# A change to a kernel

A Trainium2 kernel in Tile for eight cores. Each change is traced through the code before it is run; then its result is given, and at the end why.

## The inputs

From the reference program:

~~~python
kernel_name = 'mk_adaln_d2_jaxref_r8_3ee3b4'
~~~

The reference program's inputs, by name, type and shape, before any split over the cores:

~~~text
L0_attn_x: bfloat16 [1, 2048, 256]
L0_attn_Wq: bfloat16 [256, 256]
L0_attn_bq: bfloat16 [256]
L0_attn_Wk: bfloat16 [256, 256]
L0_attn_bk: bfloat16 [256]
L0_attn_Wv: bfloat16 [256, 256]
L0_attn_bv: bfloat16 [256]
L0_ffn_router_w: bfloat16 [8, 256]
L0_ffn_gate_w: bfloat16 [8, 256, 176]
L0_ffn_up_w: bfloat16 [8, 256, 176]
L0_ffn_down_w: bfloat16 [8, 176, 256]
L0_ffn_s_gate_w: bfloat16 [256, 352]
L0_ffn_s_gate_b: bfloat16 [352]
L0_ffn_s_up_w: bfloat16 [256, 352]
L0_ffn_s_up_b: bfloat16 [352]
L0_ffn_s_down_w: bfloat16 [352, 256]
L0_ffn_s_down_b: bfloat16 [256]
L0_c: bfloat16 [1, 256]
L0_wmod: bfloat16 [256, 1536]
L1_attn_A_l: bfloat16 [32, 32]
L1_attn_r_l: bfloat16 [1]
L1_attn_B_l: bfloat16 [32, 32]
L1_attn_C_l: bfloat16 [32, 32]
L1_ffn_weight: bfloat16 [256, 256]
L1_ffn_bias: bfloat16 [256]
L1_c: bfloat16 [1, 256]
L1_wmod: bfloat16 [256, 1536]
~~~

## The kernel

This version passes the check below. Parts that the changes do not touch are left out, as marked.

~~~python
import numpy as np
import concourse.bass as bass
import concourse.tile as tile
from concourse import mybir
from concourse.libnrt import PhysicalAddress
from concourse.replica_groups import get_dma_mask_from_physical, logical_to_physical_core_id
F32 = mybir.dt.float32
BF = mybir.dt.bfloat16
ALU = mybir.AluOpType
ACT = mybir.ActivationFunctionType
AX = mybir.AxisListType
ET = mybir.EngineType
LIMIT = float((4 * 64) ** 2)
P = 128
CORES = [list(range(8))]
def input_shard_spec():
    return {"L0_attn_x": (None, ("core_a", "core_b", "hbm"), None)}
class K:
    def __init__(self, tc, ins, outs):
        self.tc, self.nc, self.ins, self.out = tc, tc.nc, ins, outs[0]
    def early_loads(self):
        nc, ins, w = self.nc, self.ins, self.w
        warm = self.warm = w.tile([P, 1], F32, name="warm")
        nc.vector.memset(warm[:], 0.0)
        self.xt = w.tile([P, 2, 256], BF, name="xt")
        nc.sync.dma_start(out=self.xt[:], in_=ins["L0_attn_x"][0].rearrange("(s p) f -> p s f", p=P))
        self.wmod = [w.tile([P, 2, 1536], BF, name=f"wmod{l}") for l in range(2)]
        self.wm = [ins[f"L{l}_wmod"].rearrange("(k p) f -> p k f", p=P) for l in range(2)]
        self.c = [w.tile([P, 2], BF, name=f"c{l}") for l in range(2)]
        nc.scalar.activation(out=warm[:], in_=warm[:], func=ACT.Exp)
        nc.sync.dma_start(out=self.c[0][:], in_=ins["L0_c"][0].rearrange("(k p) -> p k", p=P))
        nc.sync.dma_start(out=self.wmod[0][:, :, 0:512], in_=self.wm[0][:, :, 0:512])
        def wload(name, key):
            t = w.tile([P, 2, 256], BF, name=name)
            nc.sync.dma_start(out=t[:], in_=ins[key].rearrange("(k p) f -> p k f", p=P))
            return t
        def col(key):
            t = w.tile([P, 2], BF, name=key + "_c")
            nc.sync.dma_start(out=t[:], in_=ins[key].rearrange("(k p) -> p k", p=P))
            return t
        self.wk = wload("wk", "L0_attn_Wk")
        bk, bq = col("L0_attn_bk"), col("L0_attn_bq")
        self.wq = wload("wq", "L0_attn_Wq")
        self.wv = wload("wv", "L0_attn_Wv")
        self.mhalf = w.tile([P, 2], F32, name="mhalf")
        nc.gpsimd.memset(self.mhalf[:], -0.5)
        self.ones = w.tile([P, P], BF, name="ones")
        nc.gpsimd.memset(self.ones[:], 1.0)
        self.idb = w.tile([P, P], BF, name="idb")
        nc.gpsimd.affine_select(out=self.idb[:], in_=self.ones[:], pattern=[[1, P]], compare_op=ALU.is_equal, fill=0.0, base=0, channel_multiplier=-1)
        junk = self.op.tile([P, 512], F32, tag="O", name="junk")
        for _ in range(34):
            nc.tensor.matmul(out=junk[:, 0:128], lhsT=self.ones[:], rhs=self.ones[:], start=True, stop=True)
        d = w.tile([P, 2, 4], BF, name="m4d")
        nc.gpsimd.affine_select(out=d[:], in_=self.ones[:, 0:8].rearrange("p (a i) -> p a i", a=2), pattern=[[-64, 2], [-16, 4]], compare_op=ALU.is_ge, fill=0.0, base=0, channel_multiplier=1)
        e = w.tile([P, 2, 4], BF, name="m4e")
        nc.gpsimd.affine_select(out=e[:], in_=d[:], pattern=[[64, 2], [16, 4]], compare_op=ALU.is_ge, fill=0.0, base=15, channel_multiplier=-1)
        m4 = w.tile([P, 4], BF, name="m4s")
        nc.gpsimd.tensor_tensor(out=m4[:], in0=e[:, 0, :], in1=e[:, 1, :], op=ALU.add)
        self.m4 = w.tile([P, 4, P], BF, name="m4")
        nc.vector.tensor_copy(out=self.m4[:], in_=m4[:].unsqueeze(2).to_broadcast([P, 4, P]))
        self.vk = w.tile([P, 2, 273], BF, name="vk")
        nc.gpsimd.memset(self.vk[:], 1.0)
        self.vmine = self.vk[:, :, 0:272].rearrange("p t (h d) -> p t h d", h=16)
        hd = w.tile([P, 8], BF, name="hd0")
        nc.gpsimd.affine_select(out=hd[:], in_=self.ones[:, 0:8], pattern=[[-16, 8]], compare_op=ALU.is_ge, fill=0.0, base=0, channel_multiplier=1)
        self.heads = w.tile([P, 8], BF, name="heads")
        nc.gpsimd.affine_select(out=self.heads[:], in_=hd[:], pattern=[[16, 8]], compare_op=ALU.is_ge, fill=0.0, base=15, channel_multiplier=-1)
        self.bkb, self.bqb = bk, bq
    def mid_loads(self):
        nc, ins, w = self.nc, self.ins, self.w
        nc.sync.dma_start(out=self.wmod[0][:, :, 512:1536], in_=self.wm[0][:, :, 512:1536])
        self.bv_r = self.row("L0_attn_bv")
        nc.sync.dma_start(out=self.c[1][:], in_=ins["L1_c"][0].rearrange("(k p) -> p k", p=P))
        self.rw = w.tile([8, 256], BF, name="rw")
        nc.sync.dma_start(out=self.rw[:], in_=ins["L0_ffn_router_w"][:, :])
    def row(self, key, n=256):
        t = self.w.tile([P, n], BF, name=key + "_r")
        self.nc.sync.dma_start(out=t[:], in_=self.ins[key].rearrange("(o f) -> o f", o=1).to_broadcast([P, n]))
        return t
    def late_loads(self):
        nc, ins, w = self.nc, self.ins, self.w
        row = self.row
        nc.sync.dma_start(out=self.wmod[1][:], in_=self.wm[1])
        self.dw_load()
        self.abc = w.tile([32, 3, 32], BF, name="abc")
        for i, n in enumerate(("A", "B", "C")):
            nc.sync.dma_start(out=self.abc[:, i, :], in_=ins[f"L1_attn_{n}_l"][:, :])
        self.r_r = row("L1_attn_r_l", 1)
        self.fw = w.tile([P, 2, 256], BF, name="fw")
        nc.sync.dma_start(out=self.fw[:], in_=ins["L1_ffn_weight"].rearrange("(k p) f -> p k f", p=P))
        self.fb_r = row("L1_ffn_bias")
        self.sdb_r = row("L0_ffn_s_down_b")
        fl = np.zeros((8, P), np.float32)
        fl[0, 0:32] = 1.0
        fld = nc.inline_tensor(fl, name="flag_c")
        self.flag = w.tile([P, 1], F32, name="flag")
        nc.sync.dma_start(out=self.flag[:], in_=fld[bass.ds(self.pid, 1), :].rearrange("o p -> p o"))
        nc.sync.dma_start(out=self.gw[:, :, 1408:1760], in_=ins["L0_ffn_s_gate_w"].rearrange("(k p) i -> p k i", p=P))
        nc.sync.dma_start(out=self.uw[:, :, 1408:1760], in_=ins["L0_ffn_s_up_w"].rearrange("(k p) i -> p k i", p=P))
        nc.sync.dma_start(out=self.sb[0:1, 0, 0:352], in_=ins["L0_ffn_s_gate_b"].rearrange("(o f) -> o f", o=1))
        nc.sync.dma_start(out=self.sb[0:1, 1, 0:352], in_=ins["L0_ffn_s_up_b"].rearrange("(o f) -> o f", o=1))
        gw = ins["L0_ffn_gate_w"].rearrange("e (k p) i -> p k e i", p=P)
        uw = ins["L0_ffn_up_w"].rearrange("e (k p) i -> p k e i", p=P)
        for k in range(2):
            nc.sync.dma_start(out=self.gw[:, k, 0:1408].rearrange("p (e i) -> p e i", e=8), in_=gw[:, k])
            nc.sync.dma_start(out=self.uw[:, k, 0:1408].rearrange("p (e i) -> p e i", e=8), in_=uw[:, k])
    def dw_load(self):
        nc, ins = self.nc, self.ins
        nc.sync.dma_start(out=self.dw[:, 0:11, :], in_=ins["L0_ffn_down_w"].rearrange("e i f -> (e i) f").rearrange("(c p) f -> p c f", p=P))
        sd = ins["L0_ffn_s_down_w"]
        nc.sync.dma_start(out=self.dw[:, 11:13, :], in_=sd[0:256, :].rearrange("(c p) f -> p c f", p=P))
        nc.sync.dma_start(out=self.dw[0:96, 13, :], in_=sd[256:352, :])
    def pads(self):
        nc, w = self.nc, self.w
        self.gw = w.tile([P, 2, 1792], BF, name="gw")
        self.uw = w.tile([P, 2, 1792], BF, name="uw")
        self.dw = w.tile([P, 14, 256], BF, name="dw")
        self.sb = w.tile([P, 2, 384], BF, name="sbias")
        nc.gpsimd.memset(self.sb[:], 0.0)
        nc.gpsimd.memset(self.gw[:, :, 1760:1792], 0.0)
        nc.gpsimd.memset(self.uw[:, :, 1760:1792], 0.0)
        nc.gpsimd.memset(self.dw[96:128, 13, :], 0.0)
        self.idf = w.tile([P, P], F32, name="idf")
        nc.gpsimd.tensor_copy(out=self.idf[:], in_=self.idb[:])
        self.cb = w.tile([P, 14, P], BF, name="cb")
        nc.gpsimd.memset(self.cb[:, 11:14, :], 0.5)
    def mod_prep(self, l):
        nc, w = self.nc, self.w
        c = self.c[l]
        ch = w.tile([P, 2], F32, name=f"mc{l}")
        nc.gpsimd.tensor_scalar(out=ch[:], in0=c[:], scalar1=0.5, scalar2=None, op0=ALU.mult)
        th = w.tile([P, 2], F32, name=f"mt{l}")
        nc.scalar.activation(out=th[:], in_=c[:], func=ACT.Tanh, scale=0.5)
        yield
        s = w.tile([P, 2], F32, name=f"ms{l}")
        nc.vector.scalar_tensor_tensor(out=s[:], in0=th[:], scalar=1.0, in1=ch[:], op0=ALU.add, op1=ALU.mult)
        yield
        hl = w.tile([P, 2, 2], BF, name=f"mhl{l}")
        nc.vector.tensor_copy(out=hl[:, :, 0], in_=s[:])
        nc.vector.tensor_tensor(out=hl[:, :, 1], in0=s[:], in1=hl[:, :, 0], op=ALU.subtract)
        yield hl
    def mod_cols(self, l, hl, blocks, name):
        nc, w = self.nc, self.w
        n = len(blocks)
        ps = self.misc([P, n, 2, 2], F32)
        for i, b in enumerate(blocks):
            for f in range(2):
                for k in range(2):
                    nc.tensor.matmul(out=ps[:, i, f, :], lhsT=self.wmod[l][:, k, b * 256 + f * P: b * 256 + (f + 1) * P],
                                     rhs=hl[:, k, :], start=(k == 0), stop=(k == 1))
        o = w.tile([P, n, 2], F32, name=name)
        nc.vector.tensor_reduce(out=o[:], in_=ps[:], axis=AX.X, op=ALU.add)
        nc.vector.tensor_scalar(out=o[:, 1, :], in0=o[:, 1, :], scalar1=1.0, scalar2=None, op0=ALU.add)
        return o
    def mod_bcast(self, l, hl):
        nc, w = self.nc, self.w
        hb = w.tile([P, 2, 2, P], BF, name=f"mhb{l}")
        nc.gpsimd.tensor_copy(out=hb[:], in_=hl[:].unsqueeze(3).to_broadcast([P, 2, 2, P]))
        return hb
    def mod_row(self, l, hb, b, nm, lo=True):
        nc, w = self.nc, self.w
        ps = self.misc([P, 256], F32)
        o = w.tile([P, 256], F32, name=nm)
        self.rows[nm] = o
        js = (0, 1) if lo else (0,)
        for k in range(2):
            for j in js:
                self.cols += 256
                nc.tensor.matmul(out=ps[:], lhsT=hb[:, k, j, :], rhs=self.wmod[l][:, k, b * 256:(b + 1) * 256],
                                 start=(k == 0 and j == 0), stop=(k == 1 and j == js[-1]))
            if lo and k == 0:
                yield 1
        nc.vector.tensor_copy(out=o[:], in_=ps[:])
        yield 1
    def clamp_gate(self, t, name):
        nc, w = self.nc, self.w
        s = w.tile(list(t.shape), F32, name=name + "_s")
        nc.vector.tensor_scalar(out=s[:], in0=t, scalar1=0.0, scalar2=2.0, op0=ALU.is_ge, op1=ALU.mult)
        m = w.tile(list(t.shape), F32, name=name + "_m")
        nc.vector.scalar_tensor_tensor(out=m[:], in0=t, scalar=-1.0, in1=t, op0=ALU.mult, op1=ALU.max)
        nc.vector.tensor_scalar(out=m[:], in0=m[:], scalar1=0.25, scalar2=None, op0=ALU.max)
        o = w.tile(list(t.shape), F32, name=name)
        nc.vector.scalar_tensor_tensor(out=o[:], in0=s[:], scalar=-1.0, in1=m[:], op0=ALU.add, op1=ALU.mult)
        return o
    def stats(self, tiles, tag):
        nc, s = self.nc, self.s
        n = len(tiles)
        st = s.tile([P, n, 6], F32, tag=tag + "st", name=tag + "st")
        mv = s.tile([P, n, 2], F32, tag=tag + "mv", name=tag + "mv")
        for i in range(n):
            nc.vector.bn_stats(out=st[:, i, :], in_=tiles[i])
            nc.vector.bn_aggr(out=mv[:, i, :], in_=st[:, i, :])
        return mv, self.rstd(mv, n, tag)
    def rstd(self, mv, n, tag):
        nc, s = self.nc, self.s
        rs = s.tile([P, n], F32, tag=tag + "rs", name=tag + "rs")
        ve = s.tile([P, n], F32, tag=tag + "ve", name=tag + "ve")
        nc.vector.tensor_scalar(out=ve[:], in0=mv[:, :, 1], scalar1=1e-5, scalar2=None, op0=ALU.add)
        nc.gpsimd.tensor_tensor(out=rs[:], in0=ve[:], in1=self.mhalf[:, 0:n], op=ALU.pow)
        return rs
    def norm(self, out, in_, mv, rs, i):
        self.nc.vector.tensor_scalar(out=out, in0=in_, scalar1=mv[:, i, 0:1], scalar2=rs[:, i:i + 1], op0=ALU.subtract, op1=ALU.mult)
    def misc(self, shape, dt):
        return self.mp.tile(shape, dt, tag="m", name="misc")
    def big(self, shape, dt):
        return self.gp.tile(shape, dt, tag="g", name="big") if self.tail else self.sp.tile(shape, dt, tag="S", name="big")
    def prep(self):
        nc, s, w = self.nc, self.s, self.w
        self.xn = w.tile([P, 2, 256], BF, name="xn")
        mp = self.mod_prep(0)
        next(mp)
        st = s.tile([P, 2, 6], F32, tag="xst", name="xst")
        mv = s.tile([P, 2, 2], F32, tag="xmv", name="xmv")
        for i in range(2):
            nc.vector.bn_stats(out=st[:, i, :], in_=self.xt[:, i, :])
        for i in range(2):
            nc.vector.bn_aggr(out=mv[:, i, :], in_=st[:, i, :])
        next(mp)
        rs = self.rstd(mv, 2, "x")
        hl = next(mp)
        for i in range(2):
            self.norm(self.xn[:, i, :], self.xt[:, i, :], mv, rs, i)
        m0c = self.mod_cols(0, hl, [0, 1], "m0c")
        self.bk = w.tile([P, 2], F32, name="bkf")
        nc.gpsimd.tensor_copy(out=self.bk[:], in_=self.bkb[:])
        self.bq = w.tile([P, 2], F32, name="bqf")
        nc.gpsimd.tensor_copy(out=self.bq[:], in_=self.bqb[:])
        pt = [self.big([P, 256], BF) for _ in range(2)]
        for i in range(2):
            for c in range(2):
                nc.tensor.transpose(out=pt[c][:, i * P:(i + 1) * P], in_=self.xn[:, i, c * P:(c + 1) * P], identity=self.idb[:])
        hT = w.tile([P, 2, 256], BF, name="hT")
        nc.vector.tensor_scalar(out=hT[:, 0, :], in0=pt[0][:], scalar1=m0c[:, 1, 0:1], scalar2=m0c[:, 0, 0:1], op0=ALU.mult, op1=ALU.add)
        nc.scalar.activation(out=hT[:, 1, :], in_=pt[1][:], func=ACT.Identity, scale=m0c[:, 1, 1:2], bias=m0c[:, 0, 1:2])
        self.kmine = w.tile([P, 2, 2, P], BF, name="kmine")
        qt = w.tile([P, 2, 256], BF, name="qt")
        self.Q = [[w.tile([P, 4, P], BF, name=f"Q{T}{c}") for c in range(2)] for T in range(2)]
        def proj(ps, wt, fo):
            for k in range(2):
                nc.tensor.matmul(out=ps, lhsT=wt[:, k, fo * P:(fo + 1) * P], rhs=hT[:, k, :], start=(k == 0), stop=(k == 1))
        def expand(eng, T, c):
            eng.tensor_tensor(out=self.Q[T][c][:], in0=qt[:, c, T * P:(T + 1) * P].unsqueeze(1).to_broadcast([P, 4, P]),
                              in1=self.m4[:], op=ALU.mult)
        pk = [self.misc([P, 256], F32) for _ in range(2)]
        pq = [self.op.tile([P, 512], F32, tag="O", name="pq") for _ in range(2)]
        for fo in range(2):
            proj(pk[fo][:], self.wk, fo)
            proj(pq[fo][:, 0:256], self.wq, fo)
            nc.vector.tensor_scalar(out=self.kmine[:, :, fo, :], in0=pk[fo][:].rearrange("p (j t) -> p j t", j=2), scalar1=self.bk[:, fo:fo + 1], scalar2=None, op0=ALU.add)
            nc.scalar.activation(out=qt[:, fo, :], in_=pq[fo][:, 0:256], func=ACT.Identity, bias=self.bq[:, fo:fo + 1])
        expand(nc.vector, 1, 0)
        expand(nc.vector, 1, 1)
        def values():
            for t in range(2):
                pv = self.misc([P, 256], F32)
                for k in range(2):
                    nc.tensor.matmul(out=pv[:], lhsT=hT[:, k, t * P:(t + 1) * P], rhs=self.wv[:, k, :], start=(k == 0), stop=(k == 1))
                nc.vector.tensor_copy(out=self.vmine[:, t, :, 0:16], in_=pv[:].rearrange("p (h d) -> p h d", d=16))
        def norms(t, out):
            sq = s.tile([P, 2, 256], BF, tag="sq", name="sq")
            nc.vector.tensor_tensor(out=sq[:] if t is qt else sq[:].rearrange("p c (j t) -> p j c t", j=2), in0=t[:], in1=t[:], op=ALU.mult)
            yield
            ps = self.misc([8, 2, 256], F32)
            for c in range(2):
                nc.tensor.matmul(out=ps[:, c, :], lhsT=self.heads[:], rhs=sq[:, c, :], start=True, stop=True)
            nc.vector.tensor_reduce(out=out, in_=ps[:], axis=AX.X, op=ALU.max)
        def rest():
            g = norms(self.kmine, self.vk[0:8, :, 272])
            next(g)
            yield 1
            for _ in g:
                pass
            self.bcast(1, self.ev[:], self.vk[:].rearrange("p j d -> p (j d)"))
            expand(nc.vector, 0, 0)
            yield 1
            expand(nc.vector, 0, 1)
            self.own_slot()
            yield 1
            self.qm = w.tile([8, 2], F32, name="qmax")
            g = norms(qt, self.qm[:])
            next(g)
            yield 2
            for _ in g:
                pass
        self.values, self.rest = values, rest
        return hl
    def exchange(self):
        nc, w, tc = self.nc, self.w, self.tc
        self.ek = w.tile([P, 8, 512], BF, name="ek")
        self.ev = w.tile([P, 8, 546], BF, name="ev")
        self.every = w.tile([32, 8, 256], BF, name="every")
        self.evo = [w.tile([P, 8, 256], BF, name=f"evo{T}") for T in range(2)]
        self.ccx = tc.collective(replica_groups=CORES, shared_outs=[self.ek[:], self.ev[:], self.every[:], self.evo[0][:], self.evo[1][:]], sems=5)
        cc = self.cc = self.ccx.__enter__()
        self.bcast(0, self.ek[:], self.kmine[:].rearrange("p j c t -> p (j c t)"))
        self.values()
    def own_slot(self):
        nc = self.nc
        nc.sync.dma_start(out=self.ek[:, bass.ds(self.pid, 1), :], in_=self.ek[:, 7:8, :])
        nc.sync.dma_start(out=self.ev[:, bass.ds(self.pid, 1), :], in_=self.ev[:, 7:8, :])
    def kv(self, slot, j):
        if slot < 0:
            return (lambda c: self.kmine[:, j, c, :]), (lambda h: self.vmine[:, j, h, :])
        kk = self.ek[:, slot, :].rearrange("p (j c t) -> p j c t", j=2, c=2)
        vv = self.ev[:, slot, :].rearrange("p (j d) -> p j d", j=2)[:, :, 0:272].rearrange("p j (h d) -> p j h d", h=16)
        return (lambda c: kk[:, j, c, :]), (lambda h: vv[:, j, h, :])
    def scores(self, st):
        nc, T, c = self.nc, st["T"], st["c"]
        kf, st["vf"] = self.kv(st["slot"], st["j"])
        S = st["S"] = self.sp.tile([P, 8, P], F32, tag="S", name="S")
        for n in (2, 4) if self.idle else (4,):
            for i in range(2):
                rows = slice(64 * i, 64 * i + 64)
                nc.tensor.matmul(out=S[:, 4 * i:4 * i + n, :], lhsT=kf(c)[rows], rhs=self.Q[T][c][rows, 0:n, :], start=True, stop=True, skip_group_check=True)
    def exp(self, st):
        pe = st["pe"] = self.s.tile([P, 8, P], BF, tag="pexp", name="pexp", bufs=4)
        self.nc.scalar.activation(out=pe[:], in_=st["S"][:], func=ACT.Exp, scale=0.25)
    def av(self, st):
        nc, T, c = self.nc, st["T"], st["c"]
        if st["first"]:
            self.O[T] = self.op.tile([P, 512], F32, tag="O", name="O")
        O = self.O[T][:, 0:272].rearrange("p (h d) -> p h d", h=16)
        for i in range(8):
            nc.tensor.matmul(out=O[:, 8 * c + i, :], lhsT=st["pe"][:, i, :], rhs=st["vf"](8 * c + i),
                             start=(st["first"] and i == 0), stop=st["last"], skip_group_check=True)
        if st["last"]:
            self.finish_half(T, c)
            if c == 1 and st["done"] is not None:
                st["done"]()
    def pump(self):
        self.cols = 0
        for g in list(self.bg):
            if g[1] > 1:
                g[1] -= 1
                continue
            try:
                g[1] = next(g[0]) or 1
            except StopIteration:
                self.bg.remove(g)
        self.idle = self.cols < 200
    def attention(self, steps):
# ... lines 343 to 345 left out
        for i in range(n):
# ... lines 347 to 353 left out
            if i == self.late_at:
                self.bg.append([self.late, 1])
            nxt = steps[i + 1] if i + 1 < n else None
            if nxt:
                self.scores(nxt)
            if self.unsafe is not None and self.clean:
                self.guard([steps[i - 1]["pe"], steps[i]["pe"], nxt["S"]])
            if i > 0:
# ... lines 362 to 370 left out
    def bound(self):
        nc, s, w = self.nc, self.s, self.w
        km = s.tile([8, 2], F32, tag="km", name="km")
        nc.vector.tensor_reduce(out=km[:], in_=self.ev[0:8].rearrange("p r (c d) -> p c r d", c=2)[:, :, :, 272], axis=AX.X, op=ALU.max)
        nc.vector.tensor_tensor(out=km[:], in0=km[:], in1=self.vk[0:8, :, 272], op=ALU.max)
        nc.vector.tensor_tensor(out=km[:], in0=km[:], in1=self.qm[:], op=ALU.mult)
        kx = s.tile([8, 1], F32, tag="kx", name="kx")
# ... lines 378 to 381 left out
        mx = s.tile([1, 1], F32, tag="kmx", name="kmx")
        nc.vector.tensor_reduce(out=mx[:], in_=px[:], axis=AX.X, op=ALU.max)
        flag = w.tile([1, 1], mybir.dt.int32, name="unsafe")
        nc.vector.tensor_scalar(out=flag[:], in0=mx[:], scalar1=LIMIT, scalar2=None, op0=ALU.is_gt)
        yield 2
        self.unsafe = nc.values_load(flag[0:1, 0:1], min_val=0, max_val=1)
    def guard(self, pending):
        nc, s, w, tc = self.nc, self.s, self.w, self.tc
        rv, self.unsafe = self.unsafe, None
        with tc.If(rv > 0):
            nc.vector.tensor_copy(out=self.ek[:, 7, :], in_=self.kmine[:].rearrange("p j c t -> p (j c t)"))
            nc.vector.tensor_copy(out=self.ev[:, 7, :], in_=self.vk[:].rearrange("p j d -> p (j d)"))
            mx = w.tile([P, 2, 2, 2, 4, P], BF, name="gmx")
            acc = s.tile([P, 2, 272], F32, tag="hid", name="gacc")
# ... lines 396 to 400 left out
            def fetch(n):
                kc = s.tile([P, 2, P], BF, tag="uc2", name="gkc")
                nc.gpsimd.tensor_copy(out=kc[:], in_=ek[:, bass.ds(n, 1), :].rearrange("p o (c t) -> p (o c) t", c=2))
                return kc
            def scores(kc, T, c, g):
                S = self.misc([P, 4, P], F32)
                rows = slice(64 * g, 64 * g + 64)
                nc.tensor.matmul(out=S[:], lhsT=kc[rows, c, :], rhs=self.Q[T][c][rows, :, :], start=True, stop=True)
                return S
            with tc.For_i(0, 16) as n:
                kc = fetch(n)
                for T, c, g in combos:
                    S = scores(kc, T, c, g)
                    nc.vector.tensor_tensor(out=mx[:, T, c, g], in0=S[:], in1=mx[:, T, c, g], op=ALU.max)
            for T, c, g in combos:
                row = s.tile([1, 4, P], BF, tag="sg4", name="grow")
                nc.gpsimd.tensor_reduce(out=row[:], in_=mx[:, T, c, g], axis=AX.C, op=ALU.max)
                pb = self.misc([P, 4, P], F32)
                nc.tensor.matmul(out=pb[:], lhsT=self.ones[0:1, :], rhs=row[:], start=True, stop=True)
                nc.vector.tensor_copy(out=mx[:, T, c, g], in_=pb[:])
            with tc.For_i(0, 16) as n:
                kc = fetch(n)
                vc = s.tile([P, 16, 17], BF, tag="gvc", name="gvc", bufs=1)
                nc.gpsimd.tensor_copy(out=vc[:].rearrange("p h d -> p (h d)"), in_=ev[:, bass.ds(n, 1), 0:272].rearrange("p o d -> p (o d)"))
                for T, c, g in combos:
                    S = scores(kc, T, c, g)
                    pf = s.tile([P, 4, P], F32, tag="th4", name="gpf")
                    nc.vector.tensor_tensor(out=pf[:], in0=S[:], in1=mx[:, T, c, g], op=ALU.subtract)
                    pe = s.tile([P, 4, P], BF, tag="sg4", name="gpe")
# ... lines 430 to 432 left out
                    for i in range(4):
                        nc.tensor.matmul(out=po[:, i, :], lhsT=pe[:, i, :], rhs=vc[:, h + i, :], start=True, stop=True)
                    a = acc[:, T, 17 * h:17 * h + 68]
                    nc.vector.tensor_tensor(out=a, in0=a, in1=po[:].rearrange("p h d -> p (h d)"), op=ALU.add)
            for T in range(2):
                O = acc[:, T, :].rearrange("p (h d) -> p h d", h=16)
                rec = s.tile([P, 16], F32, tag="rec16", name="grec")
                nc.vector.reciprocal(out=rec[:], in_=O[:, :, 16])
                t = s.tile([P, 16, 16], F32, tag="att16", name="gatt")
                nc.vector.tensor_tensor(out=t[:], in0=O[:, :, 0:16], in1=rec[:].unsqueeze(2).to_broadcast([P, 16, 16]), op=ALU.mult)
                t2 = t[:].rearrange("p h d -> p (h d)")
                nc.vector.tensor_tensor(out=t2, in0=t2, in1=self.ga0[:], op=ALU.mult)
                nc.vector.tensor_tensor(out=self.base[T][:], in0=self.base[T][:], in1=t2, op=ALU.add)
                for c in range(2):
                    nc.vector.memset(self.Q[T][c][:], 0.0)
# ... lines 448 to 454 left out
    def a(self):
        next(self.first, None)
    def finish_half(self, T, c):
        nc, s, w = self.nc, self.s, self.w
        O = self.O[T][:, 0:272].rearrange("p (h d) -> p h d", h=16)
        if c == 0:
            self.x1[T] = w.tile([P, 256], F32, name=f"x1_{T}")
            self.st1[T] = w.tile([P, 2, 6], F32, name=f"st1_{T}")
        n = 8
        hs, fs = slice(8 * c, 8 * c + n), slice(P * c, P * c + 16 * n)
        rec = s.tile([P, n], F32, tag=f"rec{n}", name="rec")
        nc.vector.reciprocal(out=rec[:], in_=O[:, hs, 16])
        x1, st = self.x1[T], self.st1[T]
        def add(fs):
            nc.vector.tensor_tensor(out=x1[:, fs], in0=x1[:, fs], in1=self.base[T][:, fs], op=ALU.add)
        t = s.tile([P, n, 16], F32, tag=f"att{n}", name="att")
        nc.vector.tensor_tensor(out=t[:], in0=O[:, hs, 0:16], in1=rec[:].unsqueeze(2).to_broadcast([P, n, 16]), op=ALU.mult)
# ... lines 472 to 474 left out
    def ffn(self, T, tail):
# ... lines 476 to 478 left out
        mv = s.tile([P, 1, 2], F32, tag="fmv", name="fmv")
        nc.vector.bn_aggr(out=mv[:, 0, :], in_=self.st1[T][:])
        rs = self.rstd(mv, 1, "f")
        if tail:
            self.a()
        xn = s.tile([P, 256], F32, tag="fxn", name="fxn")
        self.norm(xn[:], x1[:], mv, rs, 0)
        x1s = w.tile([P, 256], F32, name=f"x1s_{T}")
        if not tail:
# ... lines 488 to 492 left out
        hf = s.tile([P, 2, P], F32, tag="hf", name="hf")
        hb = s.tile([P, 2, P], BF, tag="hb", name="hb")
# ... lines 495 to 511 left out
        hid = s.tile([P, 14, P], BF, tag="hid", name="hid")
        cn = s.tile([P, 8], F32, tag="cn", name="cn")
        cb = self.cb
        def logits():
            pl = self.misc([P, 8], F32)
            self.cols += 256
            for c in range(2):
                nc.tensor.matmul(out=pl[:], lhsT=hf[:, c, :], rhs=self.rT[:, c, :], start=(c == 0), stop=(c == 1))
            return pl
        def route(pl):
            lg = s.tile([P, 8], F32, tag="lg", name="lg")
            nc.vector.tensor_copy(out=lg[:], in_=pl[:])
            mx = s.tile([P, 8], F32, tag="mx", name="mx")
            nc.vector.max(out=mx[:], in_=lg[:])
            mid = s.tile([P, 1], F32, tag="mid", name="mid")
            nc.vector.tensor_scalar(out=mid[:], in0=mx[:, 0:1], scalar1=mx[:, 1:2], scalar2=-0.5, op0=ALU.add, op1=ALU.mult)
            mk = s.tile([P, 8], F32, tag="mk", name="mk")
            nc.vector.tensor_scalar(out=mk[:], in0=lg[:], scalar1=mx[:, 1:2], scalar2=0.5 if tail else 0.25, op0=ALU.is_ge, op1=ALU.mult)
            return lg, mid, mk
        def route2(lg, mid, mk, between=None):
            th = s.tile([P, 8], F32, tag="el", name="rth")
            nc.scalar.activation(out=th[:], in_=lg[:], func=ACT.Tanh, bias=mid[:, 0:1])
            if between:
                between()
            nc.vector.scalar_tensor_tensor(out=cn[:], in0=th[:], scalar=1.0, in1=mk[:], op0=ALU.add, op1=ALU.mult)
        def route_t():
            pc = self.op.tile([8, 512], F32, tag="O", name="pc")[:, 0:P]
            nc.tensor.transpose(out=pc, in_=cn[:], identity=self.idf[:])
            cT = s.tile([8, P], BF, tag="cT", name="cT")
            nc.vector.tensor_copy(out=cT[:], in_=pc)
            return cT
        def spread(cT):
            cd = self.dram.tile([8, P], BF, name="cd")
            nc.sync.dma_start(out=cd[:], in_=cT[:])
            r = 0
            while r < 1408:
                n = min(176 - r % 176, P - r % P)
                nc.sync.dma_start(out=cb[r % P:r % P + n, r // P, :], in_=cd[r // 176:r // 176 + 1, :].to_broadcast([n, P]))
                r += n
        def gate_up(ch, pg, pu, halves=(0, 1)):
            sh = ch >= 11
            self.cols += 256 * len(halves)
            for u in halves:
                wt, ps = ((self.gw, pg), (self.uw, pu))[u]
                for k in range(2):
                    nc.tensor.matmul(out=ps, lhsT=wt[:, k, ch * P:(ch + 1) * P], rhs=hb[:, k, :], start=(k == 0), stop=(k == 1 and not sh))
                if sh:
                    nc.tensor.matmul(out=ps, lhsT=self.sb[:, u, (ch - 11) * P:(ch - 10) * P], rhs=self.ones[:], start=False, stop=True)
        def act(a, n, pg, pu):
            th = s.tile([P, n, P], F32, tag="th2", name="th")
            nc.scalar.activation(out=th[:], in_=pg, func=ACT.Tanh, scale=0.5)
            sg = s.tile([P, n, P], BF, tag="sg2", name="sg")
            nc.vector.scalar_tensor_tensor(out=sg[:], in0=th[:], scalar=1.0, in1=pg, op0=ALU.add, op1=ALU.mult)
            nc.vector.tensor_tensor(out=hid[:, a:a + n, :], in0=sg[:], in1=pu, op=ALU.mult)
            nc.gpsimd.tensor_tensor(out=hid[:, a:a + n, :], in0=hid[:, a:a + n, :], in1=cb[:, a:a + n, :], op=ALU.mult)
        def down(pd, ch, i, hid):
            self.cols += 256
            nc.tensor.matmul(out=pd, lhsT=hid[:, ch, :], rhs=self.dw[:, ch, :], start=(i == 0), stop=(i == 13))
        pd = self.op.tile([P, 512], F32, tag="O", name="pd")[:, 0:256] if tail else None
        if tail:
            hidf = hid[:].rearrange("p c t -> p (c t)")
            hT = s.tile([P, 14, P], BF, tag="hT", name="hT2", bufs=1)
            done = 0
            def half(wt, u, a, n, ps):
                for k in range(2):
                    nc.tensor.matmul(out=ps[:, 0:n], lhsT=hb[:, k, :], rhs=wt[:, k, a:a + n], start=(k == 0), stop=(k == 1 and a < 1408))
                if a == 1408:
                    nc.tensor.matmul(out=ps[:, 0:n], lhsT=self.ones[0:1, :], rhs=self.sb[0:1, u, 0:n], start=False, stop=True)
            def group(a, n, between=None):
                pg, pu = self.big([P, 512], F32), self.big([P, 512], F32)
                half(self.gw, 0, a, n, pg)
                if between:
                    between()
                half(self.uw, 1, a, n, pu)
                return a, n, pg, pu
            def silu(g):
                a, n, pg, pu = g
                sg = s.tile([P, 4, P], BF, tag="sg4", name="sg")[:].rearrange("p c t -> p (c t)")
                nc.scalar.activation(out=sg[:, 0:n], in_=pg[:, 0:n], func=ACT.Silu)
                return sg
            def hidden(g, sg):
                a, n, pg, pu = g
                if a == 1408:
                    nc.vector.tensor_tensor(out=hidf[:, a:a + n], in0=sg[:, 0:n], in1=pu[:, 0:n], op=ALU.mult)
                    return
                for e in range(a // 176, (a + n) // 176):
                    cs = slice(176 * e - a, 176 * e - a + 176)
                    nc.vector.scalar_tensor_tensor(out=hidf[:, 176 * e:176 * e + 176], in0=sg[:, cs], scalar=cn[:, e:e + 1], in1=pu[:, cs], op0=ALU.mult, op1=ALU.mult)
            def turn(a, n):
                pt = self.misc([P, 3, P], BF)
                for j in range(n):
                    nc.tensor.transpose(out=pt[:, j, :], in_=hid[:, a + j, :], identity=self.idb[:])
                return pt
            def evict(a, n, pt):
                nc.scalar.copy(out=hT[:, a:a + n, :], in_=pt[:, 0:n, :])
            def downs(a, n):
                nonlocal done
                for ch in range(a, a + n):
                    down(pd, ch, done, hT)
                    done += 1
# ... lines 612 to 638 left out
        else:
            tiles = {}
            def chunk(ch):
                a = ch - ch % 2
                if ch % 2 == 0:
                    tiles[a] = self.op.tile([P, 2, 2, P], F32, tag="O", name="gu") if ch == 12 else self.misc([P, 2, 2, P], F32)
                gate_up(ch, tiles[a][:, 0, ch % 2, :], tiles[a][:, 1, ch % 2, :])
            def pair(a):
                act(a, 2, tiles[a][:, 0], tiles[a][:, 1])
# ... lines 648 to 665 left out
            pd = self.op.tile([P, 512], F32, tag="O", name="pd")[:, 0:256]
# ... lines 667 to 679 left out
        x2 = w.tile([P, 256], F32, name=f"x2_{T}")
# ... lines 681 to 685 left out
    def mix_first(self, x2):
        nc, s, w = self.nc, self.s, self.w
        st = s.tile([P, 6], F32, tag="mst", name="mst")
        mv = s.tile([P, 1, 2], F32, tag="mmv", name="mmv")
        nc.vector.bn_stats(out=st[:], in_=x2[:])
        nc.vector.bn_aggr(out=mv[:, 0, :], in_=st[:])
        rs = self.rstd(mv, 1, "m")
        xn = s.tile([P, 256], BF, tag="fxm", name="fxm")
        self.norm(xn[:], x2[:], mv, rs, 0)
        yield 1
        hm = s.tile([P, 256], F32, tag="hm", name="hm")
        nc.vector.tensor_tensor(out=hm[:], in0=xn[:], in1=self.cap1[:], op=ALU.mult)
        h3 = w.tile([P, 256], BF, name="h3")
        nc.vector.tensor_tensor(out=h3[:], in0=hm[:], in1=self.sa1[:], op=ALU.add)
        self.bcast(2, self.every[:], h3[0:32, :])
        b3 = w.tile([P, 256], F32, name="b3_0")
        xg = s.tile([P, 256], F32, tag="fxg", name="fxg")
# ... lines 703 to 707 left out
        mh = w.tile([P, 2, P], BF, name="mh")
        pm = self.misc([P, 2, P], F32)
        for c in range(2):
            nc.tensor.matmul(out=pm[:, c, :], lhsT=h3[:, c * P:(c + 1) * P], rhs=self.MT[:], start=True, stop=True)
        pc = self.op.tile([P, 2, 256], F32, tag="O", name="pc")
        for c in range(2):
            nc.tensor.matmul(out=pc[:, c, :], lhsT=self.idb[:], rhs=self.KG[:, c, :], start=(c == 0), stop=False, skip_group_check=True)
        yield 1
        uw = s.tile([32, 2, 256], BF, tag="uw32", name="uw32")
        pu = self.misc([32, 2, 256], F32)
        for i in range(2):
            nc.tensor.matmul(out=pu[:, i, :], lhsT=self.abcT[:, 1 + i, :], rhs=self.every[:, 0, :], start=True, stop=True)
        nc.scalar.copy(out=uw[:], in_=pu[:])
        nc.scalar.copy(out=mh[:], in_=pm[:])
        yield 1
        att = w.tile([P, 2, 256], BF, name="att1")
        ps = self.misc([P, 2, 256], F32)
        for c in range(2):
            nc.tensor.matmul(out=ps[:, c, :], lhsT=uw[:, 0, c * P:(c + 1) * P], rhs=uw[:, 1, :], start=True, stop=True)
        yield 1
        for c in range(2):
            nc.vector.scalar_tensor_tensor(out=att[:, c, :], in0=ps[:, c, :], scalar=0.0, in1=(self.ga1, self.ga1z)[c][:], op0=ALU.max, op1=ALU.mult)
        yield 1
        pa = self.big([P, 256], F32)
        for c in range(2):
            nc.tensor.matmul(out=pa[:], lhsT=mh[:, c, :], rhs=att[:, c, :], start=(c == 0), stop=(c == 1))
        x3 = w.tile([P, 256], F32, name="x3_0")
        nc.vector.tensor_tensor(out=x3[:], in0=pa[:], in1=b3[:], op=ALU.add)
        yield 1
        attr = self.attr = w.tile([P, 2, 256], BF, name="attr")
        for c in range(2):
            for k in range(2):
                nc.tensor.matmul(out=pc[:, c, :], lhsT=self.MC[:, k, c * P:(c + 1) * P], rhs=att[:, k, :], start=False, stop=(k == 1), skip_group_check=True)
        nc.scalar.copy(out=attr[:], in_=pc[:])
        yield 1
# ... lines 743 to 745 left out
        G = self.G = self.big([P, 256], F32)
        nc.tensor.matmul(out=G[:], lhsT=self.ones[0:1, :], rhs=self.G2b[:], start=True, stop=False)
        for k in range(2):
            nc.tensor.matmul(out=G[:], lhsT=self.m1b[:, 2, k, :], rhs=att[:, k, :], start=False, stop=(k == 1))
# ... lines 750 to 752 left out
    def turned(self, x, alloc):
        nc = self.nc
        pt = alloc([P, 2, P], F32)
        o = self.s.tile([P, 2, P], BF, tag="hb", name="xT")
        for c in range(2):
            nc.tensor.transpose(out=pt[:, c, :], in_=x[:, c * P:(c + 1) * P], identity=self.idf[:])
        nc.scalar.copy(out=o[:], in_=pt[:])
        return o
    def mix_rest(self, x2):
        nc, s, w = self.nc, self.s, self.w
        st = s.tile([P, 6], F32, tag="fst", name="fst")
        mv = s.tile([P, 1, 2], F32, tag="fmv", name="fmv")
        nc.vector.bn_stats(out=st[:], in_=x2[:])
        nc.vector.bn_aggr(out=mv[:, 0, :], in_=st[:])
        rs = self.rstd(mv, 1, "f")
        xT = self.turned(x2, self.misc)
        self.a()
        b3 = w.tile([P, 256], F32, name="b3_1")
# ... lines 771 to 775 left out
        x3 = w.tile([P, 256], F32, name="x3_1")
        nc.vector.scalar_tensor_tensor(out=x3[:], in0=pa[:], scalar=rs[:, 0:1], in1=b3[:], op0=ALU.mult, op1=ALU.add)
        for _ in self.last(1, x3):
            pass
    def last(self, T, x3):
        nc, s, w = self.nc, self.s, self.w
        alloc = self.misc if T else self.big
        st = s.tile([P, 6], F32, tag="fst", name="fst")
        mv = s.tile([P, 1, 2], F32, tag="fmv", name="fmv")
        x3s = w.tile([P, 256], F32, name=f"x3s_{T}")
        nc.vector.bn_stats(out=st[:], in_=x3[:])
        nc.vector.bn_aggr(out=mv[:, 0, :], in_=st[:])
        rs = self.rstd(mv, 1, "f" if T else "m")
        (nc.vector if T else nc.gpsimd).tensor_tensor(out=x3s[:], in0=x3[:], in1=self.R4s[:], op=ALU.add)
        yield 1
# ... lines 791 to 796 left out
        fin = w.tile([P, 256], BF, name="fin1") if T else self.evo[0][:, 0, :]
        if T:
            nc.vector.scalar_tensor_tensor(out=fin[:], in0=po[:], scalar=rs[:, 0:1], in1=x3s[:], op0=ALU.mult, op1=ALU.add)
        else:
            t = s.tile([P, 256], F32, tag="fxn", name="fin_t")
            nc.scalar.mul(out=t[:], in_=po[:], mul=rs[:, 0:1])
            nc.gpsimd.tensor_tensor(out=fin, in0=t[:], in1=x3s[:], op=ALU.add)
        self.gather(T, fin[:] if T else fin)
    def spin(self, n, alloc):
        junk = alloc([P, 512], F32)
        for _ in range(n):
            self.nc.tensor.matmul(out=junk[:], lhsT=self.ones[:], rhs=self.gw[:, 0, 0:512], start=True, stop=True)
    def bcast(self, i, every, src):
        sem = self.cc.sems[i]
        self.cc.remote_dma_broadcast_einops(every, src, remote_sem=sem, repeat="R p f -> S p R f")
        self.cc.wait_inc(sem, 16, acquire=[every])
    def gather(self, T, fin):
        nc, cc, sem, evo = self.nc, self.cc, self.cc.sems[3 + T], self.evo[T]
# ... lines 815 to 826 left out
    def late_prep(self, hl0):
# ... lines 828 to 839 left out
        R1 = w.tile([P, 256], F32, name="R1")
        R2 = w.tile([P, 256], F32, name="R2")
# ... lines 842 to 844 left out
        self.base = [w.tile([P, 256], F32, name=f"base{T}") for T in range(2)]
        for T in range(2):
            b = self.base[T]
            nc.gpsimd.tensor_tensor(out=b[:], in0=self.xn[:, T, :], in1=R1[:], op=ALU.mult)
            nc.gpsimd.tensor_tensor(out=b[:], in0=b[:], in1=R2[:], op=ALU.add)
# ... lines 850 to 857 left out
        self.rT = w.tile([P, 2, 8], F32, name="rT")
# ... lines 859 to 863 left out
        self.m1c = w.tile([P, 6, 2], F32, name="m1c")
# ... lines 865 to 867 left out
        self.rf = w.tile([P, 1], F32, name="rf")
        nc.gpsimd.tensor_copy(out=self.rf[:], in_=self.r_r[:])
        self.m1b = w.tile([P, 3, 2, P], BF, name="m1b")
        nc.gpsimd.tensor_copy(out=self.m1b[:, 0], in_=self.m1c[:, 0, :].unsqueeze(2).to_broadcast([P, 2, P]))
        nc.gpsimd.tensor_scalar(out=self.m1b[:, 1], in0=self.m1c[:, 1, :].unsqueeze(2).to_broadcast([P, 2, P]), scalar1=1.0 / 256.0, scalar2=None, op0=ALU.mult)
        nc.gpsimd.tensor_scalar(out=self.m1b[:, 2], in0=self.m1c[:, 4, :].unsqueeze(2).to_broadcast([P, 2, P]), scalar1=self.rf[:, 0:1], scalar2=None, op0=ALU.mult)
        yield 2
        self.clean = True
        yield 2
        self.clean = False
# ... lines 878 to 880 left out
        self.cap1 = w.tile([P, 256], F32, name="cap1")
        nc.vector.tensor_scalar(out=self.cap1[:], in0=self.rows["ca1"][:], scalar1=1.0, scalar2=None, op0=ALU.add)
        yield 1
        yield from self.mod_row(1, hb1, 2, "ga1r")
        self.ga1 = self.clamp_gate(self.rows["ga1r"][:], "ga1")
        yield 1
        self.G1 = w.tile([P, 256], F32, name="G1")
        self.G2 = w.tile([P, 256], F32, name="G2")
        nc.gpsimd.tensor_tensor(out=self.G1[:], in0=self.cap1[:], in1=self.ga1[:], op=ALU.mult)
        nc.gpsimd.tensor_tensor(out=self.G2[:], in0=self.sa1[:], in1=self.ga1[:], op=ALU.mult)
        self.G2b = w.tile([1, 256], BF, name="G2b")
        nc.gpsimd.tensor_copy(out=self.G2b[:], in_=self.G2[0:1, :])
        self.ga1z = w.tile([P, 256], F32, name="ga1z")
        nc.gpsimd.affine_select(out=self.ga1z[:], in_=self.ga1[:], pattern=[[1, 256]], compare_op=ALU.not_equal, fill=0.0, base=-(127 * 256 + 255), channel_multiplier=256)
        yield from self.mod_row(1, hb1, 5, "gb1r")
        gb1 = self.clamp_gate(self.rows["gb1r"][:], "gb1")
        yield 1
        self.R4 = w.tile([P, 256], F32, name="R4")
        nc.gpsimd.tensor_tensor(out=self.R4[:], in0=self.fb_r[:], in1=gb1[:], op=ALU.mult)
        ab = w.tile([P, 2], F32, name="absum")
        nc.vector.tensor_reduce(out=ab[:], in_=self.fw[:], axis=AX.X, op=ALU.add, apply_absolute_value=True)
        al = w.tile([P, 2], F32, name="alpha")
        nc.vector.scalar_tensor_tensor(out=al[:], in0=ab[:], scalar=1.0 / 256.0, in1=gbc[:], op0=ALU.mult, op1=ALU.mult)
        sg = w.tile([P, 2, 256], BF, name="sgnw")
        nc.vector.tensor_scalar(out=sg[:], in0=self.fw[:], scalar1=0.0, scalar2=2.0, op0=ALU.is_ge, op1=ALU.mult)
        for k in range(2):
            nc.vector.tensor_scalar(out=sg[:, k, :], in0=sg[:, k, :], scalar1=-1.0, scalar2=al[:, k:k + 1], op0=ALU.add, op1=ALU.mult)
        self.abcT = w.tile([32, 3, 32], BF, name="abcT")
# ... lines 909 to 914 left out
        self.bw = w.tile([P, 2, 256], BF, name="bwT")
        nc.vector.tensor_copy(out=self.bw[:].rearrange("p c (k o) -> p c k o", k=2), in_=pt[:])
        cm = s.tile([P, 2, 256], F32, tag="cm", name="cm", bufs=1)
# ... lines 918 to 920 left out
        self.KG = w.tile([P, 2, 256], BF, name="KG")
        nc.gpsimd.tensor_tensor(out=self.KG[:], in0=cm[:], in1=self.G1[:].unsqueeze(1).to_broadcast([P, 2, 256]), op=ALU.mult)
        self.MC = w.tile([P, 2, 256], BF, name="MC")
        for k in range(2):
            nc.gpsimd.tensor_scalar(out=self.MC[:, k, :], in0=cm[:, k, :], scalar1=self.m1c[:, 5, k:k + 1], scalar2=self.rf[:, 0:1], op0=ALU.mult, op1=ALU.mult)
        mt = w.tile([P, P], BF, name="MTA")
        nf = w.tile([P, 1], F32, name="nflag")
# ... lines 928 to 939 left out
        self.R4s = w.tile([P, 256], F32, name="R4s")
        self.bw2 = w.tile([P, 2, 256], BF, name="bw2")
# ... lines 942 to 944 left out
    def down_prep(self):
        nc, w = self.nc, self.w
        self.R3 = w.tile([P, 256], F32, name="R3")
        nc.gpsimd.tensor_tensor(out=self.R3[:], in0=self.sdb_r[:], in1=self.gb0[:], op=ALU.mult)
        for ch in range(14):
            nc.vector.tensor_tensor(out=self.dw[:, ch, :], in0=self.dw[:, ch, :], in1=self.gb0[:], op=ALU.mult)
            yield 1
    def run(self):
        tc, nc = self.tc, self.nc
        with tc.sbuf_pool(name="w", bufs=1) as self.w, tc.sbuf_pool(name="s", bufs=2) as self.s, \
             tc.tile_pool(name="dram", bufs=1, space=bass.MemoryType.DRAM) as self.dram, tc.psum_pool(name="op", bufs=2) as self.op, tc.psum_pool(name="mp", bufs=2) as self.mp, \
# ... lines 956 to 958 left out
            self.sp = sp.__enter__()
            self.O, self.tail = [None, None], False
            self.early_loads()
            self.mid_loads()
# ... lines 963 to 968 left out
            self.bg = [[rest, 1]]
            self.x1, self.st1 = [None, None], [None, None]
            def start_a():
                self.first = self.ffn(0, False)
                self.bg.append([self.first, 1])
            steps = []
            own = [(-1, j) for j in range(2)]
            rem = [(s, j) for s in range(7) for j in range(2)]
            for T, ks, first, last, done in ((1, own, True, False, None), (0, own, True, False, None), (0, rem, False, True, start_a), (1, rem, False, True, None)):
                for i, (slot, j) in enumerate(ks):
                    for c in range(2):
# ... lines 980 to 982 left out
            self.late, self.late_at = late, 5
            self.idle, self.cols, self.unsafe, self.clean = False, 0, None, False
            self.tail = False
            self.attention(steps)
            assert not self.bg
            self.a()
            self.a()
            self.tail = True
            sp.__exit__(None, None, None)
            with tc.psum_pool(name="gp", bufs=4, reuse_waits="tile") as self.gp:
                self.spin(2, self.big)
                self.a()
                self.spin(3, self.big)
                for _ in self.ffn(1, True):
                    pass
                for _ in self.first:
                    pass
            self.ccx.__exit__(None, None, None)
def kernel(tc, ins, outs):
    K(tc, ins, outs).run()
~~~

## The check

Each version is built for the chip and then run in the instruction-level simulator with its race detector on. The run must end, and the outputs must be finite and agree with the reference within bounds. A version can fail by a data race, a semaphore race, a deadlock, NaN or inf, wrong values, a read of memory that it has not written, or a refusal by the build. The simulator fills memory that was never written with NaN and refuses most reads of bytes that still belong to an earlier tile. Tile gives a tile its slot at its first write; tiles of one tag take their slots in the order in which the code first writes them, while other ready work may be reordered; a deadlock over slots is found when the kernel is built.

## Change 1, to the kernel above

~~~diff
--- before.py
+++ after.py
@@ -42,8 +42,6 @@
         bk, bq = col("L0_attn_bk"), col("L0_attn_bq")
         self.wq = wload("wq", "L0_attn_Wq")
         self.wv = wload("wv", "L0_attn_Wv")
-        self.mhalf = w.tile([P, 2], F32, name="mhalf")
-        nc.gpsimd.memset(self.mhalf[:], -0.5)
         self.ones = w.tile([P, P], BF, name="ones")
         nc.gpsimd.memset(self.ones[:], 1.0)
         self.idb = w.tile([P, P], BF, name="idb")
@@ -195,9 +193,7 @@
     def rstd(self, mv, n, tag):
         nc, s = self.nc, self.s
         rs = s.tile([P, n], F32, tag=tag + "rs", name=tag + "rs")
-        ve = s.tile([P, n], F32, tag=tag + "ve", name=tag + "ve")
-        nc.vector.tensor_scalar(out=ve[:], in0=mv[:, :, 1], scalar1=1e-5, scalar2=None, op0=ALU.add)
-        nc.gpsimd.tensor_tensor(out=rs[:], in0=ve[:], in1=self.mhalf[:, 0:n], op=ALU.pow)
+        nc.gpsimd.tensor_scalar(out=rs[:], in0=mv[:, :, 1], scalar1=1e-5, scalar2=-0.5, op0=ALU.add, op1=ALU.pow)
         return rs
     def norm(self, out, in_, mv, rs, i):
         self.nc.vector.tensor_scalar(out=out, in0=in_, scalar1=mv[:, i, 0:1], scalar2=rs[:, i:i + 1], op0=ALU.subtract, op1=ALU.mult)
~~~

### Trace

1. The hunks in order.
 - Hunk 1, `early_loads`: removes the tile `mhalf` ([P, 2] F32, pool `w`, bufs=1) and `nc.gpsimd.memset(self.mhalf[:], -0.5)`. No other line of the hunk changes.
 - Hunk 2, `rstd`: removes the tile `ve` (tags `xve`, `fve`, `mve` in pool `s`, bufs=2), the VectorE add of 1e-5, and the GpSimd `tensor_tensor` with `ALU.pow`. It adds one `nc.gpsimd.tensor_scalar(out=rs[:], in0=mv[:, :, 1], scalar1=1e-5, scalar2=-0.5, op0=ALU.add, op1=ALU.pow)`.

2. Does any printed line still name `mhalf`? Its printed uses are the definition, the memset and `in1=self.mhalf[:, 0:n]` in `rstd`; all three go. The left-out parts of late_prep and others could name it, but it is a [P, 2] constant made for `rstd`, and no printed line outside `rstd` reads it. No printed reader is left dangling.

3. What does the new instruction compute? op0 applies first: var + 1e-5; then op1: (var + 1e-5) raised to -0.5. The operand order of the second op is taken to be in0-result pow scalar2, like that of the first op in `norm`, `op0=ALU.subtract, op1=ALU.mult`, with the mean subtracted from in0. In the old line in0 was the base and in1 = -0.5 the exponent. The same formula results. With var >= 0 the base is at least 1e-5, so the greatest result is about 316, finite. No NaN arises from a negative base, as `bn_aggr` gives a variance.

4. Shapes: `mv` is [P, n, 2]; `mv[:, :, 1]` is [P, n] with an element step of 2; `rs` is [P, n]. For "x", n=2: elements 1 and 3 of each partition, 8 bytes apart. For "f" and "m", n=1. Output and input counts agree, and the starts are at byte 4 of the tile, a multiple of 4 as fp32 requires. All operands are in SBUF; GpSimd has no PSUM access, and `mv` comes from pool `s`, an SBUF pool, so the move of the read from VectorE to GpSimd stays within the rules.

5. Is a two-op `tensor_scalar` on GpSimd legal with immediate scalars? The kernel issues `nc.gpsimd.tensor_scalar(... scalar1=self.m1c[:, 5, k:k + 1], scalar2=self.rf[:, 0:1], op0=ALU.mult, op1=ALU.mult)` for `MC`, so the two-op form exists there, and `scalar1=0.5` for `ch` and `scalar1=1.0 / 256.0` show immediates. Is `pow` legal there? GpSimd executes `ALU.pow` in the removed `tensor_tensor`; in `tensor_scalar` it is a different instruction with the same ALU enumeration. The Trainium skill does not say which ALU ops each GpSimd instruction takes. Nothing printed rejects it, but this stays the residual doubt.

6. Ordering. Before: VectorE `bn_aggr` writes `mv`; VectorE writes `ve`; GpSimd waits for `ve`. After: GpSimd reads `mv` directly. Tile tracks the read-after-write from tile accesses and emits the semaphore, so the read waits for `bn_aggr`; for "x" it waits for both `bn_aggr` writes to `mv[:, i, :]`. `norm` reads `mv[:, i, 0:1]` and `rs` on VectorE, after the GpSimd write of `rs`, a tracked dependency as before.

7. Reuse of `mv`: tags `fmv` and `mmv` have two slots each. With the GpSimd read, the release of an `mv` tile now depends on GpSimd as well. Uses of `fmv`: `ffn(0)`, then `ffn(1)`, `mix_rest`, and `last(1)`. The third needs the first released; its accessors (`bn_aggr`, the pow, `norm`) all precede in program order and depend on nothing later. No cycle can form: the pow needs only `mv` and an `rs` slot, whose older tile is released by `norm` or a read of `rs` in the same chain. In `last(1)` and `mix_rest`, `rs` is read by `scalar=rs[:, 0:1]` with the matmul result; `frs` takes the same slots as before, since its tile and write order are unchanged.

8. Queue neighbours on GpSimd: the pow keeps its place in the queue, only its input changes. In `early_loads`, the dropped memset precedes `memset(self.ones)`, and nothing read it but `rstd`. In `prep`, the mean and variance wait came through `ve`; now through `mv`. VectorE between `bn_aggr` and `norm` loses one op, with no wait attached that others relied on: `s` in `mod_prep` waits for `th` and `ch` on its own. The cross-core Q7 hazard does not apply: each core reads its own partitions, written by VectorE.

9. Space shrinks: `mhalf` and three `ve` tags go, a few bytes each before padding. No later tile grows.

10. Precision: the intermediate var + 1e-5 was rounded to fp32 in SBUF; now it stays inside the instruction, fp32 by the elementwise path. The difference is at most rounding, far below the BF16 steps downstream.

11. Weighing. No race, stale read or changed value follows from the printed lines. The riskiest new access is GpSimd's read of `mv[:, :, 1]`; it is closed by the tracked write `nc.vector.bn_aggr(out=mv[:, i, :], ...)` and by `mv` lying in SBUF pool `s`. The remaining doubt is a refusal of `pow` as op1 in GpSimd's `tensor_scalar`; the existing two-op and pow uses on that engine speak against it. The forecast is that the version passes.

Verdict before the run: it passes the check (chance of passing: 88 in 100).

### Result

The version was refused by the build.

~~~text
AssertionError: tensor_scalar on nc.gpsimd: op0=add and op1=pow must each be one of bypass, add, subtract, mult, max, min, is_equal, is_gt, is_ge, is_le, is_lt, the Pool engine's TENSOR_SCALAR op set (neuron-cc: NCC_IXCG966 "Instruction engine check failed (Pool)"; a bit-vector op pair is a Vector-engine-only form there, NCC_IBIR766). not_equal and the bit-vector ops run on nc.vector.tensor_scalar; divide, pow, mod and abs_max on neither engine's tensor_scalar
~~~

## Trying a fix

The message concerns one instruction, the `nc.gpsimd.tensor_scalar` that the change put into `rstd`. Its op0=add is in the Pool engine's listed set for that instruction; its op1=pow is not, and pow is refused on VectorE's `tensor_scalar` too. Step 5 left this open as a doubt, and step 11 weighed it the wrong way: pow in `tensor_tensor` proves nothing for `tensor_scalar`. A repair that keeps pow has to supply it through the GpSimd `tensor_tensor` that the passing kernel used, whose exponent must be a tensor, so `mhalf` and its memset return. The add can stay on GpSimd, written straight into `rs`, so `ve` and the VectorE instruction stay removed. No other printed `tensor_scalar` uses pow; `rstd` serves all the tags x, f and m.

~~~diff
--- before.py
+++ after.py
@@ -43,4 +43,6 @@
         self.wq = wload("wq", "L0_attn_Wq")
         self.wv = wload("wv", "L0_attn_Wv")
+        self.mhalf = w.tile([P, 2], F32, name="mhalf")
+        nc.gpsimd.memset(self.mhalf[:], -0.5)
         self.ones = w.tile([P, P], BF, name="ones")
         nc.gpsimd.memset(self.ones[:], 1.0)
@@ -194,5 +196,6 @@
         nc, s = self.nc, self.s
         rs = s.tile([P, n], F32, tag=tag + "rs", name=tag + "rs")
-        nc.gpsimd.tensor_scalar(out=rs[:], in0=mv[:, :, 1], scalar1=1e-5, scalar2=-0.5, op0=ALU.add, op1=ALU.pow)
+        nc.gpsimd.tensor_scalar(out=rs[:], in0=mv[:, :, 1], scalar1=1e-5, scalar2=None, op0=ALU.add)
+        nc.gpsimd.tensor_tensor(out=rs[:], in0=rs[:], in1=self.mhalf[:, 0:n], op=ALU.pow)
         return rs
     def norm(self, out, in_, mv, rs, i):
~~~

The `tensor_scalar` now holds only add, which the message lists, and pow is back in the form that built before. The new risk is the in-place pow on `rs`: input and output are the same elements on the same partitions, as in `late_prep`'s in-place `b[:]` ops, and Tile orders it after the add and before `norm`. The fp32 values match the old ones. `mhalf` returns to its former size and `ve` stays gone, so space does not grow. A second hidden fault is unlikely. Chance of passing: 95 in 100.

The patched version passed the check.

The run confirms that the build accepts the add alone in GpSimd's `tensor_scalar` and the in-place `pow` in `tensor_tensor`; the patched version was not run on a chip. The patch cures the fault. It gives up two parts of the change: `mhalf` with its memset stays, and one fused instruction becomes two. The add could also go back to VectorE through `ve`, which would give up more of the change.

## Why change 1 failed

The rule that decides the case comes from the message: each op of a `tensor_scalar` on `nc.gpsimd` must be in that instruction's own set, whatever another instruction on the engine accepts. The assertion falls in the build, before anything is simulated. The passing kernel was protected by its split: a VectorE add into `ve`, then the power on GpSimd with a tensor of exponents.

On a chip. The build refuses this version, so no program exists and nothing reaches a chip.

The trace in hindsight. Step 11 went wrong. Step 5 had asked the right question, found that nothing printed rejects the form, and left the doubt open. Step 11 set the doubt aside because "the existing two-op and pow uses on that engine speak against it", and from that made the false forecast that the version passes. Two separate permissions were joined: `tensor_scalar` with `mult` and `mult` (the `MC` line), and `pow` inside `tensor_tensor`.

The printed code gave a hint: the original paid for a `ve` tile, a constant tile and a VectorE add when the two-op form was in use elsewhere. Every `nc.gpsimd.tensor_scalar` printed in the kernel before the change has `mult` only. That is evidence short of proof.

Step 7 also lists the `fmv` uses incompletely: `last` takes `tag="fmv"` for either T, while the tag it passes to `rstd` depends on T, so a call with T=0 would add one. It does not change the outcome. The patched version keeps the GpSimd read of `mv[:, :, 1]` that step 11 examined, and passes.

To carry over. When a change puts an op into `tensor_scalar`, or moves the instruction to another engine, check each op against that instruction's own op set on that engine. `pow` accepted in `nc.gpsimd.tensor_tensor` does not carry over to `tensor_scalar`.
